# A change to a kernel

A Trainium2 kernel in raw Bass. Each change is traced through the code before it is run; then its result is given, and at the end why.

## The inputs

From the reference program:

~~~python
kernel_name = 'mk_prb_d2_jaxref_r8_fa9b73'
~~~

The reference program's inputs, by name, type and shape:

~~~text
L0_attn_x: float32 [4, 1024, 128]
L0_attn_Wqkv: float32 [128, 384]
L0_attn_bqkv: float32 [384]
L0_attn_Wout: float32 [128, 128]
L0_attn_bout: float32 [128]
L0_ffn_wqkv: float32 [24, 128]
L0_ffn_w1: float32 [8, 704, 128]
L0_ffn_w2: float32 [8, 128, 352]
L1_attn_W_in: float32 [128, 512]
L1_attn_conv_k: float32 [4, 128, 256]
L1_attn_conv_b: float32 [256]
L1_attn_W_x: float32 [256, 96]
L1_attn_W_dt: float32 [64, 256]
L1_attn_b_dt: float32 [256]
L1_attn_A_log: float32 [256, 16]
L1_attn_D: float32 [256]
L1_attn_W_out: float32 [256, 128]
L1_ffn_w_gate: float32 [352, 128]
L1_ffn_w_up: float32 [352, 128]
L1_ffn_w_down: float32 [128, 352]
~~~

## The kernel

This version passes the check below. Parts that the changes do not touch are left out, as marked.

~~~python
from contextlib import ExitStack
import numpy as np
import concourse.bass as bass
from concourse import mybir
F32 = mybir.dt.float32
BF16 = mybir.dt.bfloat16
I32 = mybir.dt.int32
U32 = mybir.dt.uint32
ALU = mybir.AluOpType
ACT = mybir.ActivationFunctionType
AX = mybir.AxisListType
P = 128
B, N = 4, 1024
TILES = N // P
HALF = N // 2
HEADS, DH = 16, 8
BAND = 64
NPAD = N + 2 * BAND
SETS = 4
# ... lines 20 to 25 stand in the diff
R_VALID = 9 * DH
# ... lines 27 to 29 left out
def program(nc, x, Wqkv, bqkv, Wout, bout, wr, w1, w2, W_in, conv_k, conv_b, W_x, W_dt, b_dt, A_log, Dp, W_out,
            w_gate, w_up, w_down, out):
# ... lines 32 to 44 stand in the diff
        win_s = sb("win_s", [P, 2 * DI])
# ... lines 46 to 53 left out
        ident = sb("ident", [P, P])
# ... lines 55 to 62 left out
        bdt_s = sb("bdt_s", [P, 2])
# ... lines 64 to 69 stand in the diff
        x1 = sb("x1", [P, TILES, P])
        xq = sb("xq", [P, TILES, P])
        xnT = sb("xnT", [P, NPAD])
# ... lines 73 to 79 stand in the diff
        du = sb("du", [P, 2, N])
# ... lines 81 to 88 stand in the diff
            hc = [[sb(f"hc{g}{j}", [P, HALF], F32, sec) for j in range(2)] for g in range(2)]
            y = [sb(f"y{g}", [P, HALF], F32, sec) for g in range(2)]
        with ExitStack() as sec:
# ... lines 92 to 101 left out
            hb = sb("hb", [P, TILES, F], F32, sec)
            tq = sb("tq", [P, 2 * F], F32, sec)
            hqT = [sb(f"hqT{i}", [P, 3, P], F32, sec) for i in range(2)]
# ... lines 105 to 113 stand in the diff
            std = [sb(f"std{k}", [P, TILES], F32, sec) for k in range(2)]
            rstd = [sb(f"rstd{k}", [P, TILES], F32, sec) for k in range(2)]
            xs = [sb(f"xs{g}", [P, TAPS - 1 + N], F32, sec) for g in range(2)]
# ... lines 117 to 123 left out
            rt = sb("rt", [P, TILES, 3 * EXPERTS], F32, sec)
            pr = sb("pr", [P, TILES, EXPERTS, EXPERTS], F32, sec)
            r64 = [sb(f"r64_{i}", [P, TILES, EXPERTS], F32, sec) for i in range(3)]
# ... lines 127 to 139 stand in the diff
            tw = sb("tw", [P, 6 * P], F32, sec)
# ... lines 141 to 146 left out
        def bank(i, n=1):
            return ps[:, i:i + n, :].rearrange("p a b -> p (a b)")
# ... lines 149 to 154 stand in the diff
        def settle(eng):
            eng.sem_inc(S["settled"], 1)
# ... lines 157 to 160 left out
        def sections(eng, M, T, C):
# ... lines 162 to 168 left out
                    barrier(eng, 5 + 3 * b1 + k)
# ... lines 170 to 175 stand in the diff
            return S[("dBu0_r", "dBu1_r")[g]], nth("dBu0_r", w * NST + n_)
# ... lines 177 to 193 left out
        def _(sp):
            for e in range(EXPERTS):
# ... lines 196 to 199 left out
                sp.dma_start(d[0:96, 2, :], w1[e, 256:F, :]).then_inc(S["st_in"][e % STAGES], 16)
# ... lines 201 to 206 stand in the diff
                k3 = ks[s]
                sp.dma_start(qs[s][R_VALID:R_VALID + 1, :, :], ones_row[0:1, 0:HPS * N].rearrange("o (h t) -> o h t", h=HPS)).then_inc(S["rowdma"], 16)
# ... lines 209 to 243 left out
            def load_b(b1, t):
                tb, n_ = divmod(t, NST)
                w = b1 * 2 + tb
                for g in range(2):
                    sp.wait_ge(*product_made(w, n_ - RING, g))
# ... lines 249 to 266 stand in the diff
                for s in range(SETS):
# ... lines 268 to 294 left out
        def _(pool):
            n = 0
            def c(ins):
                nonlocal n
                n += 1
                ins.then_inc(S["cst"], 1)
                pool.wait_ge(S["cst"], n)
            c(pool.memset(ident[:, :], 0.0))
            c(pool.affine_select(out=ident[:, :], in_=ident[:, :], compare_op=ALU.not_equal, fill=1.0, base=0,
                                 pattern=[[-1, P]], channel_multiplier=1))
            c(pool.tensor_copy(identb[:, :], ident[:, :]))
            c(pool.memset(mask_q[:, :], 0.0))
            c(pool.affine_select(out=mask_q[:, :], in_=mask_q[:, :], compare_op=ALU.is_ge, fill=NEG, base=0,
                                 pattern=[[1, 2 * P]], channel_multiplier=-1))
            c(pool.affine_select(out=mask_q[:, :], in_=mask_q[:, :], compare_op=ALU.is_ge, fill=NEG, base=2 * BAND,
                                 pattern=[[-1, 2 * P]], channel_multiplier=1))
            c(pool.memset(mask_k[:, :], 0.0))
            c(pool.affine_select(out=mask_k[:, 0:P], in_=mask_k[:, 0:P], compare_op=ALU.is_ge, fill=NEG, base=0,
                                 pattern=[[-1, P]], channel_multiplier=1))
            c(pool.affine_select(out=mask_k[:, P:2 * P], in_=mask_k[:, P:2 * P], compare_op=ALU.is_ge, fill=NEG, base=0,
                                 pattern=[[1, P]], channel_multiplier=-1))
            c(pool.memset(zerob[:, :], 0.0))
# ... lines 317 to 322 stand in the diff
                                     pattern=[[-1, 2 * NST]], channel_multiplier=1))
            c(pool.memset(wout_s[:, :, :], 0.0))
# ... lines 325 to 330 stand in the diff
            pool.memset(ones_row[:, :], 1.0).then_inc(S["rowset"], 1)
# ... lines 332 to 334 left out
            pool.memset(r3[:, :, BAND + N:NPAD], NEG).then_inc(S["rowset"], 1)
            for name, k in CREDIT.items():
                pool.sem_inc(S[name], k)
            def C(b0, b1):
                if b1 is not None:
                    pool.tensor_copy(x1[:, :, :], x0[:, :, :]).then_inc(S["x1_r"], 1)
                    pool.wait_ge(S["x1_r"], b1 + 1)
                if b0 is not None:
                    for a in range(2):
                        pool.wait_ge(S["hi_r"], b0 * 2 + a + 1)
                        pool.tensor_tensor(rest[:, :], full[:, :], part[:, 0, :], ALU.subtract).then_inc(S["rest1_r"], 1)
# ... lines 346 to 351 stand in the diff
                def add(t, g):
                    tb, n_ = divmod(t, NST)
# ... lines 354 to 374 left out
                for e in range(2 * EXPERTS):
# ... lines 376 to 379 left out
                    for g in range(2):
                        if e:
                            add(2 * e, g)
                        make(2 * e + 2, g)
# ... lines 384 to 389 stand in the diff
# ... lines 390 to 404 left out
        def _(act):
# ... lines 406 to 431 left out
            act.activation(A_s[:, :, :], al_s[:, :, :], ACT.Exp).then_inc(S["a_neg"], 1)
            for e in range(EXPERTS):
                for k in range(3):
# ... lines 435 to 444 stand in the diff
            act.mul(wdT[:, 0:2, :], bank(0)[:, 0:256].rearrange("p (c h) -> p c h", c=2), 0.5)
            act.mul(wdT[0:96, 2, :], bank(0)[0:96, 256:384], 0.5).then_inc(S["wg_c"], 1)
            act.copy(wrT[:, :], bank(1)[:, 0:24]).then_inc(S["wg_c"], 1)
            def C(b0, b1):
# ... lines 449 to 469 left out
                for g in range(2):
# ... lines 471 to 473 left out
                    if b0 is not None and g == 0:
# ... lines 475 to 477 left out
                        act.activation(pr[:, :, :, :], pr[:, :, :, :], ACT.Exp).then_inc(S["rexp_o"], 1)
                if b1 is not None:
                    act.wait_ge(S["dbc_p"], b1 * 2 + 1)
# ... lines 481 to 487 stand in the diff
                if b1 is not None:
                    for g in range(2):
                        act.wait_ge(S["z_r"], b1 * 2 + g + 1)
                        act.activation(delta[:, g, :], delta[:, g, :], ACT.Exp).then_inc(S["sp_r"], 1)
                    act.wait_ge(S["dbc_p"], b1 * 2 + 2)
                    act.copy(bc[:, :], bank(0, 2)[0:96, :]).then_inc(S["dbc_r"], 1)
                if b1 is not None:
                    for g in range(2):
# ... lines 496 to 510 stand in the diff
                    tb, n_ = divmod(t, NST)
                    t = (b1 * 2 + tb) * NST + n_
# ... lines 513 to 527 stand in the diff
                    act.wait_ge(S["nmT_p"], nth("nmT_p", v))
                    act.wait_ge(S["mp_out"], v * 16 + 1)
                    act.copy(nmT[:, :], bank(5).bitcast(BF16)[0:3 * HPS, :]).then_inc(S["nmT_r"], 1)
# ... lines 531 to 552 left out
                def gather(s, half):
                    act.wait_ge(S["pv_p"], nth("pv_p", (b0 * SETS + s) * TILES + 4 * half + 3))
                    act.copy(att[:, s, half * HALF:(half + 1) * HALF], bank(4 + half)).then_inc(S["o_c"], 1)
# ... lines 556 to 573 left out
        def _(pe):
# ... lines 575 to 598 left out
            def C(b0, b1):
# ... lines 600 to 652 left out
                if b0 is not None:
# ... lines 654 to 656 left out
                    t.then_inc(S["v_p"], 1)
                    pe.wait_ge(S["full_r"], b0 * 2 + 1)
                if b1 is not None:
                    pe.wait_ge(S["dbc_r"], b1 * 2 + 1)
                    for g in range(2):
# ... lines 662 to 667 stand in the diff
                        for g in range(2):
                            t = pe.matmul(bank(h)[0:96, :], wbc_in[:, g, :, :].rearrange("p r c -> p (r c)"), u[:, g, h * HALF:(h + 1) * HALF],
# ... lines 670 to 700 stand in the diff
                    tb, n_ = divmod(t, NST)
                    t = (b1 * 2 + tb) * NST + n_
                    pe.wait_ge(S["hc_r"], nth("hc_r", 2 * (t - 1) + 1))
                    pe.matmul(bank(4), sel[:, NST + n_:NST + n_ + 1].broadcast_to([96, P]),
                              bcp[:, tb * HALF:(tb + 1) * HALF], start=True, stop=True).then_inc(S["cc_p"], 1)
                def add(t):
# ... lines 707 to 709 left out
                    for g in range(2):
                        pe.wait_ge(S["hc_r"], nth("hc_r", 2 * ((b1 * 2 + tb) * NST + n_) + g))
# ... lines 712 to 739 stand in the diff
                        return
                    pe.wait_ge(S["max_r"], nth("max_r", (b0 * SETS + s) * TILES + i - 2))
# ... lines 742 to 750 left out
                def gate(i):
# ... lines 752 to 766 left out
                def down(i):
                    f = b1 * TILES + i
                    pe.wait_ge(S["hqT_r"], nth("hqT_r", f))
                    pe.wait_ge(S["res_r"], nth("res_r", f - 2))
                    o = bank(6 + i % 2)[:, 0:P]
                    for g in range(2):
                        pe.matmul(o, u[:, g, i * P:(i + 1) * P], wo2_s[:, g, :], start=(g == 0), stop=False)
                    for c, (f0, m) in enumerate(CH):
                        t = pe.matmul(o, hqT[i % 2][0:m, c, :], wdT[0:m, c, :], start=False, stop=(c == 2))
                    t.then_inc(S["dn_p"], 1)
# ... lines 777 to 864 left out
        def _(dve):
# ... lines 866 to 889 left out
            def C(b0, b1):
# ... lines 891 to 934 left out
                if b0 is not None:
                    high_part(0)
                    dve.wait_ge(S["rt_p"], b0 + 1)
                    dve.tensor_copy(rt[:, :, :], bank(0)[:, 0:TILES * 24].rearrange("p (i c) -> p i c", i=TILES)).then_inc(S["rt_r"], 1)
# ... lines 939 to 961 left out
                    settle(dve)
                    for i in range(TILES):
# ... lines 964 to 983 stand in the diff
                        dve.tensor_tensor(vaug[:, 4 * k:4 * k + 4, :, 0:DH], bank(6 + k).rearrange("p (j h c) -> p j h c", j=4, h=HEADS),
                                          bv3.broadcast_to([P, 4, HEADS, DH]), ALU.add).then_inc(S["v_r"], 1)
                if b1 is not None:
# ... lines 987 to 992 stand in the diff
# ... lines 993 to 1004 left out
                if b0 is not None:
                    dve.wait_ge(S["x0_in"], b0 + 1)
                    dve.wait_ge(S["v_r"], b0 * 3 + 3)
# ... lines 1008 to 1011 left out
# ... lines 1012 to 1040 stand in the diff
                    dve.wait_ge(S["carry_r"], b1 * (4 * NST + 1) + 1 + (2 * t - 1 + g if t else 0))
                    tb, n_ = divmod(t, NST)
                    t = (b1 * 2 + tb) * NST + n_
                    dve.wait_ge(S["dA_r"], 2 * t + g + 1)
                    dve.wait_ge(*product_made(b1 * 2 + tb, n_, g))
                    dve.tensor_tensor_scan(hs[g][:, :], decay_bank(g), dBu[g][n_ % 2][:, :], carry[:, g, n_:n_ + 1],
                                           ALU.mult, ALU.add).then_inc(S["h_s"], 1)
                def times_c(t, g):
                    if b1 is None:
                        return
                    tb, n_ = divmod(t, NST)
                    t = (b1 * 2 + tb) * NST + n_
                    dve.wait_ge(S["h_s"], nth("h_s", 2 * t + g))
                    dve.wait_ge(S["cc_p"], t + 1)
                    k = (b1 * 2 + tb) * (NST - 1) + max(n_ - 2, 1) - 1 if n_ >= 2 else (b1 * 2 + tb - 1) * (NST - 1) + NST - 3 + n_
                    dve.wait_ge(S["y_r"], nth("y_r", 2 * k + g))
                    dve.tensor_tensor(hc[g][n_ % 2][:, :], hs[g][:, :], bank(4), ALU.mult).then_inc(S["hc_r"], 1)
                    dve.tensor_copy(carry[:, g, n_:n_ + 1], hs[g][:, HALF - 1:HALF]).then_inc(S["carry_r"], 1)
                def finish(tb):
                    if b1 is None:
                        return
                    w = b1 * 2 + tb
                    dve.wait_ge(S["y_r"], nth("y_r", 2 * (w + 1) * (NST - 1) - 1))
                    for g in range(2):
                        uh = u[:, g, tb * HALF:(tb + 1) * HALF]
                        dve.scalar_tensor_tensor(out=uh, in0=uh, scalar=D_s[:, g:g + 1], in1=y[g][:, :] if b0 is not None else bank(2 * tb + g), op0=ALU.mult, op1=ALU.add)\
# ... lines 1067 to 1101 stand in the diff
                def maxima(s, i):
                    if b0 is None:
                        return
                    dve.wait_ge(S["s1_p"], (b0 * SETS + s) * TILES + i + 1)
# ... lines 1106 to 1120 left out
                            dve.tensor_tensor(res[:, i, :], x1[:, i, :], bank(6 + i % 2)[:, 0:P], ALU.add).then_inc(S["res_r"], 1)
# ... lines 1122 to 1133 left out
                    dve.tensor_tensor(nmp[:, :, 2, :], nmr[:, :, :], nmp[:, :, 1, :], ALU.subtract).then_inc(S["nm_lo"], 1)
# ... lines 1135 to 1161 left out
                for s in (0, 2):
                    first_pass(s)
                    split_max(s)
                    first_pass(s + 1)
# ... lines 1166 to 1171 stand in the diff
                        xa = x0[:, 4 * h:4 * h + 4, :]
                        dve.tensor_tensor(xa, xa, bank(6 + h).rearrange("p (i d) -> p i d", i=4), ALU.add).then_inc(S["x0_r"], 1)
                    dve.wait_ge(S["x0_r"], b0 * 2 + 2)
# ... lines 1175 to 1186 stand in the diff
    "q_round", "den_r", "g_p", "a_p", "cc_p", "settled", "section", "h_s", "st_tr", "rowset",
    "pad", "rowdma", "stack_in", "x_in", "hi_r", "mid_r", "lo_r", "b_out", "part_out", "nmT_r", "mp_out", "mp_in", "pv_p",
    "res_r", "o_out", "cst", "x1_r", "rest1_r", "hc_r", "yy_r", "y_r", "q_over", "q_done", "w_in", "a_neg",
# ... lines 1190 to 1196 stand in the diff
        'L1_attn_W_in', 'L1_attn_conv_k', 'L1_attn_conv_b', 'L1_attn_W_x', 'L1_attn_W_dt', 'L1_attn_b_dt', 'L1_attn_A_log',
# ... lines 1198 to 1211 left out
~~~

## The check

Each version is built for the chip and then run in the instruction-level simulator with its race detector on. The run must end, and the outputs must be finite and agree with the reference within bounds. A version can fail by a data race, a semaphore race, a deadlock, NaN or inf, wrong values, a read of memory that it has not written, or a refusal by the build. The simulator fills memory that was never written with NaN and refuses most reads of bytes that still belong to an earlier tile.

## Change 1, to the kernel above

~~~diff
--- before.py
+++ after.py
@@ -20,6 +20,13 @@
 HPS = HEADS // SETS
 EXPERTS, F = 8, 352
 CH = [(0, 128), (128, 128), (256, 96)]
+FP = 3 * P
+NBLK = 2 * N // P + EXPERTS - 1
+GRP = 4
+NGRP = (NBLK + GRP - 1) // GRP
+SLOTS = NGRP * GRP * P
+WRING = 4
+WROW = 2 * FP + 3 * P
 DI, NST, DTR, TAPS = 256, 16, 64, 4
 BLK = 16
 NEG = -1.0e30
@@ -32,13 +39,14 @@
     parts_d = nc.dram_tensor("parts_d", [2, 3, P, N], BF16, kind="Internal").ap()
     maxp_d = nc.dram_tensor("maxp_d", [3 * HPS, N], BF16, kind="Internal").ap()
     b_d = nc.dram_tensor("b_d", [NST, N], F32, kind="Internal").ap()
+    we_d = nc.dram_tensor("we_d", [EXPERTS, P, WROW], F32, kind="Internal").ap()
+    xs_d = nc.dram_tensor("xs_d", [SLOTS, P], F32, kind="Internal").ap()
+    ys_d = nc.dram_tensor("ys_d", [SLOTS, P], F32, kind="Internal").ap()
     with ExitStack() as ctx:
         def sb(name, shape, dt=F32, where=ctx):
             return where.enter_context(nc.sbuf_tensor(name, shape, dt))
         def sem(name):
             return ctx.enter_context(nc.semaphore(name))
-        w1T = sb("w1T", [P, EXPERTS, 2 * F])
-        w2T = sb("w2T", [P, EXPERTS, 3, P])
         wqkv_s = sb("wqkv_s", [P, 3 * P])
         wout_s = sb("wout_s", [P, SETS, P])
         wrT = sb("wrT", [P, 3 * EXPERTS])
@@ -64,6 +72,10 @@
         D_s = sb("D_s", [P, 2])
         A_s = sb("A_s", [P, 2, NST])
         iota8 = sb("iota8", [P, EXPERTS])
+        iota_b = sb("iota_b", [1, NBLK])
+        ones8 = sb("ones8", [P, EXPERTS])
+        before = sb("before", [P, P], BF16)
+        ones_b = sb("ones_b", [P, P], BF16)
         eps_s = sb("eps_s", [P, 1])
         one_s = sb("one_s", [P, 1])
         x0 = sb("x0", [P, TILES, P])
@@ -73,7 +85,10 @@
         qs = [sb(f"qs{s}", [P, HPS, N], BF16) for s in range(2)]
         ks = [sb(f"ks{s}", [P, HPS, NPAD], BF16) for s in range(2)]
         vaug = sb("vaug", [P, TILES + 1, HEADS, DH + 1])
-        score = sb("score", [P, TILES, EXPERTS])
+        xn0 = sb("xn0", [P, TILES, P])
+        pwt = sb("pwt", [P, 2, TILES])
+        slot_i = sb("slot_i", [P, 2, TILES], U32)
+        ei = sb("ei", [1, NBLK], I32)
         sres = sb("sres", [P, 2, N])
         u = sb("u", [P, 2, N])
         delta = sb("delta", [P, 2, N])
@@ -81,8 +96,12 @@
         bcp = sb("bcp", [96, N], BF16)
         carry = sb("carry", [P, 2, NST])
         with ExitStack() as sec:
-            sa = [sb(f"sa{i}", [P, HALF], F32, sec) for i in range(4)]
-            hT = [sb(f"hT{i}", [P, 3, HALF], F32, sec) for i in range(2)]
+            sa = [sb(f"sa{i}", [P, FP], F32, sec) for i in range(2)]
+            hT = [sb(f"hT{i}", [P, FP], F32, sec) for i in range(2)]
+            wb = [sb(f"wb{i}", [P, WROW], F32, sec) for i in range(WRING)]
+            xsb = [sb(f"xsb{i}", [P, GRP, P], F32, sec) for i in range(2)]
+            xT = [sb(f"xT{i}", [P, GRP * P], F32, sec) for i in range(2)]
+            ysb = [sb(f"ysb{i}", [P, GRP, P], F32, sec) for i in range(2)]
             bs = [sb(f"bs{i}", [P, HALF], F32, sec) for i in range(RING)]
             dBu = [[sb(f"dBu{g}{j}", [P, HALF], F32, sec) for j in range(2)] for g in range(2)]
             hs = [sb(f"hs{g}", [P, HALF], F32, sec) for g in range(2)]
@@ -105,9 +124,10 @@
             amax = sb("amax", [P, 4, 2 * F // BLK], F32, sec)
             rinv = sb("rinv", [P, 4, 2 * F // BLK], F32, sec)
             res = sb("res", [P, TILES, P], F32, sec)
+            yg = sb("yg", [P, 2, TILES, P], F32, sec)
         with ExitStack() as sec:
             x_in = sb("x_in", [P, TILES, P], F32, sec)
-            xn = [sb(f"xn{k}", [P, TILES, P], F32, sec) for k in range(2)]
+            xn = [xn0, sb("xn1", [P, TILES, P], F32, sec)]
             xnT1 = sb("xnT1", [P, N], F32, sec)
             stats = sb("stats", [P, TILES, 6], F32, sec)
             mv = [sb(f"mv{k}", [P, TILES, 2], F32, sec) for k in range(2)]
@@ -127,13 +147,23 @@
             top = sb("top", [P, TILES, 8], F32, sec)
             topi = sb("topi", [P, TILES, 8], U32, sec)
             topf = sb("topf", [P, TILES, 8], F32, sec)
-            pw = [sb(f"pw{i}", [P, TILES], F32, sec) for i in range(3)]
-            eqs = sb("eqs", [P, TILES, EXPERTS], F32, sec)
+            pw = sb("pw", [P, TILES], F32, sec)
+            chosen = [sb(f"chosen{k}", [P, TILES, EXPERTS], F32, sec) for k in range(2)]
+            either = sb("either", [P, TILES, EXPERTS], BF16, sec)
+            place = sb("place", [P, TILES, EXPERTS], F32, sec)
+            nblk = sb("nblk", [P, EXPERTS], F32, sec)
+            upto = sb("upto", [P, EXPERTS], F32, sec)
+            base = sb("base", [P, EXPERTS], F32, sec)
+            slot_f = sb("slot_f", [P, 2, TILES], F32, sec)
+            past = sb("past", [1, NBLK, EXPERTS], F32, sec)
+            ei_f = sb("ei_f", [1, NBLK], F32, sec)
             amx = sb("amx", [P, TILES * P // BLK], F32, sec)
             rix = sb("rix", [P, TILES * P // BLK], F32, sec)
         with ExitStack() as sec:
             st1 = [sb(f"st1_{i}", [P, 6, P], F32, sec) for i in range(STAGES)]
             st2 = [sb(f"st2_{i}", [P, F], F32, sec) for i in range(STAGES)]
+            wst = sb("wst", [P, EXPERTS, WROW], F32, sec)
+            zz = sb("zz", [P, GRP, P], F32, sec)
             stg_s = sb("stg_s", [P, 6, P], F32, sec)
             std_s = sb("std_s", [P, F], F32, sec)
             wr_s = sb("wr_s", [3 * EXPERTS, P], F32, sec)
@@ -149,6 +179,9 @@
         S = {name: sem(name) for name in SIGNALS}
         S["st_in"] = [sem(f"st_in{i}") for i in range(STAGES)]
         S["b_in"] = [sem(f"b_in{i}") for i in range(RING)]
+        S["wb_in"] = [sem(f"wb_in{i}") for i in range(WRING)]
+        S["xs_in"] = [sem(f"xs_in{i}") for i in range(2)]
+        S["ys_out"] = [sem(f"ys_out{i}") for i in range(2)]
         block = ctx.enter_context(nc.Block())
         def nth(name, k):
             return k + 1 + CREDIT.get(name, 0)
@@ -170,6 +203,10 @@
             for k, section in enumerate((C, M, T)):
                 section(None, B - 1)
                 barrier(eng, 2 + 3 * B + k)
+        def blocks_at(e):
+            return range((NBLK * e + 15) // 16, (NBLK * (e + 1) + 15) // 16)
+        def loads_of(r):
+            return len(range(r, NBLK, WRING))
         def decay_bank(g):
             return bank((5, 7)[g])
         def product_made(w, n_, g):
@@ -201,6 +238,14 @@
                 sp.dma_start(d[:, 3:5, :], w1[e, F:F + 256, :].rearrange("(c p) d -> p c d", p=P)).then_inc(S["st_in"][e % STAGES], 16)
                 sp.dma_start(d[0:96, 5, :], w1[e, F + 256:2 * F, :]).then_inc(S["st_in"][e % STAGES], 16)
                 sp.dma_start(st2[e % STAGES][:, :], w2[e]).then_inc(S["st_in"][e % STAGES], 16)
+            sp.wait_ge(S["wpad"], 4)
+            for e in range(EXPERTS):
+                sp.wait_ge(S["st_cp"], 3 * e + 3)
+                sp.dma_start(we_d[e], wst[:, e, :]).then_inc(S["we_out"], 16)
+            for g in range(NGRP):
+                sp.dma_start(xs_d[g * GRP * P:(g + 1) * GRP * P, :].rearrange("(s p) d -> p s d", p=P), zz[:, :, :]).then_inc(S["xz"], 16)
+            sp.wait_ge(S["we_out"], 16 * EXPERTS)
+            sp.wait_ge(S["xz"], 16 * NGRP)
             sp.wait_ge(S["rowset"], 3)
             sp.wait_ge(S["pad"], 2)
             for s in range(2):
@@ -249,18 +294,57 @@
                     settle(sp)
                 sp.dma_start(bs[n_ % RING][:, :], b_d[n_:n_ + 1, tb * HALF:(tb + 1) * HALF].broadcast_to([P, HALF]))\
                     .then_inc(S["b_in"][n_ % RING], 16)
+            def load_weights(b0, j):
+                if j >= WRING:
+                    sp.wait_ge(S["dn_b"], b0 * NBLK + j - WRING + 1)
+                    settle(sp)
+                e = sp.value_load(ei[0:1, j:j + 1], min_val=0, max_val=EXPERTS - 1)
+                sp.dma_start(wb[j % WRING][:, :], we_d[bass.ds(e, 1), :, :].rearrange("o p c -> p (o c)")).then_inc(S["wb_in"][j % WRING], 16)
+            def load_rows(b0, g):
+                if g >= 2:
+                    sp.wait_ge(S["xt_p"], b0 * NGRP + g - 1)
+                    settle(sp)
+                sp.dma_start(xsb[g % 2][:, :, :], xs_d[g * GRP * P:(g + 1) * GRP * P, :].rearrange("(s p) d -> p s d", p=P))\
+                    .then_inc(S["xs_in"][g % 2], 16)
+            def store_rows(b0, g):
+                sp.wait_ge(S["ym_r"], b0 * NGRP + g + 1)
+                settle(sp)
+                sp.dma_start(ys_d[g * GRP * P:(g + 1) * GRP * P, :].rearrange("(s p) d -> p s d", p=P), ysb[g % 2][:, :, :])\
+                    .then_inc(S["ys_out"][g % 2], 16)
             def M(b0, b1):
                 if b1 is not None:
                     for t in range(RING):
                         load_b(b1, t)
                 if b0 is not None:
+                    sp.wait_ge(S["ei_r"], b0 + 1)
+                    settle(sp)
+                    for j in range(WRING):
+                        load_weights(b0, j)
+                    sp.wait_ge(S["sc_out"], b0 * 256 + 256)
+                    settle(sp)
+                    for g in range(2):
+                        load_rows(b0, g)
                     for s in range(2):
                         for a in range(2):
                             stack(a, s)
-                if b1 is not None:
-                    for t in range(RING, 2 * NST):
-                        load_b(b1, t)
-                if b0 is not None:
+                for e in range(16):
+                    if b1 is not None:
+                        for t in (2 * e, 2 * e + 1):
+                            if t + RING < 2 * NST:
+                                load_b(b1, t + RING)
+                    if b0 is not None:
+                        for j in blocks_at(e):
+                            if j + WRING < NBLK:
+                                load_weights(b0, j + WRING)
+                            if j % GRP == 0 and j // GRP + 2 < NGRP:
+                                load_rows(b0, j // GRP + 2)
+                            if j % GRP == 2 and j > GRP:
+                                store_rows(b0, j // GRP - 1)
+                if b0 is not None:
+                    store_rows(b0, NGRP - 1)
+                    for r in range(2):
+                        sp.wait_ge(S["ys_out"][r], (b0 + 1) * 16 * (NGRP // 2))
+                        settle(sp)
                     sp.wait_ge(S["stack_in"], b0 * 16 * 72 + 16 * 36)
                     settle(sp)
             def T(b0, b1):
@@ -317,6 +401,11 @@
             c(pool.memset(eps_s[:, :], 1e-5))
             c(pool.memset(one_s[:, :], 1.0))
             c(pool.iota(iota8[:, :], pattern=[[1, EXPERTS]], base=0, channel_multiplier=0, allow_small_or_imprecise_dtypes=True))
+            c(pool.iota(iota_b[:, :], pattern=[[1, NBLK]], base=0, channel_multiplier=0, allow_small_or_imprecise_dtypes=True))
+            c(pool.memset(ones8[:, :], 1.0))
+            c(pool.memset(ones_b[:, :], 1.0))
+            c(pool.affine_select(out=before[:, :], in_=ones_b[:, :], compare_op=ALU.is_gt, fill=0.0, base=0,
+                                 pattern=[[1, P]], channel_multiplier=-1))
             c(pool.memset(sel[:, :], 0.0))
             for j in range(3):
                 c(pool.affine_select(out=sel[:, :], in_=sel[:, :], compare_op=ALU.not_equal, fill=1.0, base=-32 * j,
@@ -325,6 +414,13 @@
             c(pool.memset(xnT[:, :], 0.0))
             c(pool.memset(vaug[:, :, :, DH:DH + 1], 1.0))
             assert n == N_CST
+            pool.memset(wst[:, :, F:FP], 0.0).then_inc(S["wpad"], 1)
+            pool.memset(wst[:, :, FP + F:2 * FP], 0.0).then_inc(S["wpad"], 1)
+            pool.wait_ge(S["wpad"], 2)
+            pool.memset(wst[96:P, :, WROW - P:WROW], 0.0).then_inc(S["wpad"], 1)
+            pool.wait_ge(S["wpad"], 3)
+            pool.memset(zz[:, :, :], 0.0).then_inc(S["wpad"], 1)
+            pool.wait_ge(S["wpad"], 4)
             for s in range(2):
                 pool.memset(ks[s][:, :, :], 0.0).then_inc(S["pad"], 1)
             pool.memset(rows[:, :], 0.0).then_inc(S["rowset"], 1)
@@ -346,6 +442,12 @@
                         pool.wait_ge(S["mid_r"], b0 * 2 + a + 1)
                         pool.tensor_tensor(part[:, 2, :], rest[:, :], part[:, 1, :], ALU.subtract).then_inc(S["lo_r"], 1)
                     pool.wait_ge(S["lo_r"], b0 * 2 + 2)
+                    pool.wait_ge(S["slot_r"], b0 + 1)
+                    settle(pool)
+                    for k in range(2):
+                        for i in range(TILES):
+                            pool.indirect_dma_start(out=xs_d, out_offset=bass.IndirectOffsetOnAxis(ap=slot_i[:, k, i:i + 1], axis=0),
+                                                    in_=xn0[:, i, :], in_offset=None).then_inc(S["sc_out"], 16)
             def M(b0, b1):
                 if b1 is None:
                     return
@@ -384,6 +486,11 @@
                 for g in range(2):
                     add(2 * NST - 1, g)
             def T(b0, b1):
+                if b0 is not None:
+                    for k in range(2):
+                        for i in range(TILES):
+                            pool.indirect_dma_start(out=yg[:, k, i, :], out_offset=None, in_=ys_d,
+                                                    in_offset=bass.IndirectOffsetOnAxis(ap=slot_i[:, k, i:i + 1], axis=0)).then_inc(S["yg_in"], 16)
                 if b1 is None:
                     return
                 quarters = [hb[:, 2 * k:2 * k + 2, :].rearrange("p i d -> p (i d)") for k in range(4)]
@@ -435,10 +542,10 @@
                     act.wait_ge(S["st_tr"], 9 * e + 3 * k + 3)
                     o = bank(3 * (e % 2) + k)
                     if k < 2:
-                        act.copy(w1T[:, e, k * F:(k + 1) * F], o[:, 0:F]).then_inc(S["st_cp"], 1)
+                        act.copy(wst[:, e, k * FP:k * FP + F], o[:, 0:F]).then_inc(S["st_cp"], 1)
                     else:
-                        act.copy(w2T[:, e, 0:2, :], o[:, 0:2 * P].rearrange("p (c h) -> p c h", c=2))
-                        act.copy(w2T[0:96, e, 2, :], o[0:96, 2 * P:3 * P]).then_inc(S["st_cp"], 1)
+                        act.copy(wst[:, e, 2 * FP:2 * FP + 2 * P], o[:, 0:2 * P])
+                        act.copy(wst[0:96, e, 2 * FP + 2 * P:WROW], o[0:96, 2 * P:3 * P]).then_inc(S["st_cp"], 1)
             act.wait_ge(S["wg_t"], 7)
             act.copy(wguT[:, :], ps[:, 6:8, 0:F]).then_inc(S["wg_c"], 1)
             act.wait_ge(S["wg_t"], 10)
@@ -481,7 +588,7 @@
                     act.copy(dtr[:, :], bank(4, 2)[0:DTR, :]).then_inc(S["dbc_r"], 1)
                 if b0 is not None:
                     act.wait_ge(S["two_i"], b0 + 1)
-                    act.activation(pw[0][:, :], pw[0][:, :], ACT.Exp).then_inc(S["two_o"], 1)
+                    act.activation(pw[:, :], pw[:, :], ACT.Exp).then_inc(S["two_o"], 1)
                     act.wait_ge(S["qk_p"], b0 * 2 + 2)
                     act.wait_ge(S["part_out"], b0 * 32 + 16)
                     act.activation(full[:, :], bank(0, 2), ACT.Identity, bias=bqk[:, 1:2]).then_inc(S["full_r"], 1)
@@ -496,15 +603,22 @@
                         act.wait_ge(S["sp_r"], b1 * 4 + g + 1)
                         act.activation(delta[:, g, :], delta[:, g, :], ACT.Ln, bias=one_s[:, :]).then_inc(S["sp_r"], 1)
             def M(b0, b1):
-                def silu(k):
-                    if b0 is None or k >= 6 * EXPERTS:
-                        return
-                    tb, k = divmod(k, 24)
-                    v = (b0 * 2 + tb) * 24 + k
-                    m = CH[k % 3][1]
+                def silu(j):
+                    v = b0 * NBLK + j
                     act.wait_ge(S["a_p"], v + 1)
-                    act.wait_ge(S["h_r"], nth("h_r", v - 4))
-                    act.activation(sa[k % 4][0:m, :], bank(k % 2)[0:m, :], ACT.Silu).then_inc(S["sa_r"], 1)
+                    if j >= 2:
+                        act.wait_ge(S["h_r"], v - 1)
+                    act.activation(sa[j % 2][:, :], bank(j % 2)[:, 0:FP], ACT.Silu).then_inc(S["sa_r"], 1)
+                def rows_turned(g):
+                    act.wait_ge(S["xt_p"], b0 * NGRP + g + 1)
+                    if g >= 2:
+                        act.wait_ge(S["g_p"], b0 * NBLK + GRP * (g - 1))
+                    act.copy(xT[g % 2][:, :], bank(6)).then_inc(S["xT_r"], 1)
+                def rows_done(g):
+                    act.wait_ge(S["dn_b"], b0 * NBLK + min(GRP * (g + 1), NBLK))
+                    if g >= 2:
+                        act.wait_ge(S["ys_out"][g % 2], (b0 * (NGRP // 2) + g // 2) * 16)
+                    act.copy(ysb[g % 2][:, :, :], bank(3).rearrange("p (s d) -> p s d", s=GRP)).then_inc(S["ym_r"], 1)
                 def decay(t, g):
                     if b1 is None:
                         return
@@ -513,15 +627,23 @@
                     act.wait_ge(S["h_s"], nth("h_s", 2 * (t - 1) + g))
                     act.activation(decay_bank(g), delta[:, g, tb * HALF:(tb + 1) * HALF], ACT.Exp,
                                    scale=A_s[:, g, n_:n_ + 1]).then_inc(S["dA_r"], 1)
-                silu(0)
                 decay(0, 0)
                 decay(0, 1)
-                for e in range(2 * EXPERTS):
-                    for k in range(3 * e + 1, 3 * e + 4):
-                        silu(k)
+                if b0 is not None:
+                    rows_turned(0)
+                for e in range(16):
+                    if b0 is not None:
+                        for j in blocks_at(e):
+                            silu(j)
+                            if j % GRP == 2 and j // GRP + 1 < NGRP:
+                                rows_turned(j // GRP + 1)
+                            if j % GRP == 1 and j > GRP:
+                                rows_done(j // GRP - 1)
                     for n_ in range(2 * e + 1, min(2 * e + 3, 2 * NST)):
                         decay(n_, 0)
                         decay(n_, 1)
+                if b0 is not None:
+                    rows_done(NGRP - 1)
             def T(b0, b1):
                 def minus_max(s):
                     v = b0 * SETS + s
@@ -662,6 +784,16 @@
                         for h in range(2):
                             t = pe.matmul(bank(4 - 2 * g + h), wdt_s[:, g * P:(g + 1) * P], dtr[:, h * HALF:(h + 1) * HALF], start=True, stop=True)
                         t.then_inc(S["dt_p"], 1)
+                if b0 is not None:
+                    pe.wait_ge(S["m_r"], b0 + 1)
+                    pe.wait_ge(S["v_r"], b0 * 3 + 3)
+                    o = bank(6)[:, 0:(TILES + 1) * EXPERTS].rearrange("p (i e) -> p i e", e=EXPERTS)
+                    pe.matmul(o[:, 0:TILES, :], before[:, :], either[:, :, :], start=True, stop=False, skip_group_check=True)
+                    for i in range(TILES):
+                        t = pe.matmul(o[:, i + 1:, :], ones_b[:, :], either[:, i:i + 1, :].broadcast_to([P, TILES - i, EXPERTS]),
+                                      start=False, stop=(i == TILES - 1), skip_group_check=True)
+                    t.then_inc(S["rk_p"], 1)
+                if b1 is not None:
                     if b0 is not None:
                         pe.wait_ge(S["full_r"], b0 * 2 + 2)
                     for h in range(2):
@@ -670,31 +802,46 @@
                                           start=(g == 0), stop=(g == 1))
                     t.then_inc(S["dbc_p"], 1)
             def M(b0, b1):
-                def up(k, gate):
-                    if b0 is None or k >= 6 * EXPERTS:
-                        return
-                    tb, k = divmod(k, 24)
-                    v = (b0 * 2 + tb) * 24 + k
-                    f0, m = CH[k % 3]
+                def turn_rows(g):
+                    pe.wait_ge(S["xs_in"][g % 2], (b0 * (NGRP // 2) + g // 2 + 1) * 16)
+                    if g:
+                        pe.wait_ge(S["xT_r"], b0 * NGRP + g)
+                    for k in range(GRP):
+                        t = pe.transpose(bank(6)[:, k * P:(k + 1) * P], xsb[g % 2][:, k, :], ident[:, :])
+                    t.then_inc(S["xt_p"], 1)
+                def up(j, gate):
+                    v = b0 * NBLK + j
                     if gate:
-                        pe.wait_ge(S["h_r"], nth("h_r", v - 2))
+                        if j:
+                            pe.wait_ge(S["h_r"], v)
                     else:
-                        pe.wait_ge(S["sa_r"], nth("sa_r", v - 2))
-                    pe.matmul(bank((2, 6)[k % 2] if gate else k % 2)[0:m, :], w1T[:, k // 3, gate * F + f0:gate * F + f0 + m],
-                              xnT[:, BAND + tb * HALF:BAND + (tb + 1) * HALF], start=True, stop=True).then_inc(S["g_p" if gate else "a_p"], 1)
-                def down(e, s):
-                    if b0 is None:
-                        return
-                    tb, e = divmod(e, EXPERTS)
-                    v = (b0 * 2 + tb) * EXPERTS + e
-                    if s == 0:
-                        pe.wait_ge(S["h_r"], nth("h_r", 3 * v + 2))
-                        pe.wait_ge(S["o_r"], nth("o_r", v - 1))
-                    for c, (f0, m) in enumerate(CH):
-                        t = pe.matmul(bank(3)[:, s * P:(s + 1) * P], hT[e % 2][0:m, c, s * P:(s + 1) * P],
-                                      w2T[0:m, e, c, :], start=(c == 0), stop=(c == 2))
-                    if s == 3:
-                        t.then_inc(S["o_p"], 1)
+                        pe.wait_ge(S["wb_in"][j % WRING], (b0 * loads_of(j % WRING) + j // WRING + 1) * 16)
+                        pe.wait_ge(S["xT_r"], b0 * NGRP + j // GRP + 1)
+                        if j >= 2:
+                            pe.wait_ge(S["sa_r"], v - 1)
+                    o = bank(2 if gate else j % 2)
+                    for c in range(3):
+                        t = pe.matmul(o[:, c * P:(c + 1) * P], wb[j % WRING][:, gate * FP + c * P:gate * FP + (c + 1) * P],
+                                      xT[j // GRP % 2][:, j % GRP * P:(j % GRP + 1) * P], start=True, stop=True)
+                    t.then_inc(S["g_p" if gate else "a_p"], 1)
+                def down(j):
+                    v = b0 * NBLK + j
+                    pe.wait_ge(S["h_r"], v + 1)
+                    if j % GRP == 0 and j:
+                        pe.wait_ge(S["ym_r"], b0 * NGRP + j // GRP)
+                    for c in range(3):
+                        t = pe.matmul(bank(3)[:, j % GRP * P:(j % GRP + 1) * P], hT[j % 2][:, c * P:(c + 1) * P],
+                                      wb[j % WRING][:, 2 * FP + c * P:2 * FP + (c + 1) * P], start=(c == 0), stop=(c == 2))
+                    t.then_inc(S["dn_b"], 1)
+                def block(j):
+                    if j == 0:
+                        turn_rows(0)
+                    if j % GRP == 2 and j // GRP + 1 < NGRP:
+                        turn_rows(j // GRP + 1)
+                    up(j, 0)
+                    if j:
+                        down(j - 1)
+                    up(j, 1)
                 def spread_c(t):
                     if b1 is None:
                         return
@@ -712,28 +859,19 @@
                         m = pe.matmul(bank(2 * tb + g), ident[:, :], hc[g][n_ % 2][:, :], start=(n_ == 0), stop=(n_ == NST - 1))
                         if n_:
                             m.then_inc(S["y_r"], 1)
-                for k in range(3):
-                    up(k, 0)
-                for e in range(2 * EXPERTS):
-                    up(3 * e, 1)
+                for e in range(16):
                     spread_c(2 * e)
                     add(2 * e - 1)
-                    up(3 * e + 3, 0)
-                    if e:
-                        down(e - 1, 0)
-                        down(e - 1, 1)
-                    up(3 * e + 1, 1)
+                    todo = blocks_at(e) if b0 is not None else ()
+                    if todo:
+                        block(todo[0])
                     spread_c(2 * e + 1)
                     add(2 * e)
-                    up(3 * e + 2, 1)
-                    if e:
-                        down(e - 1, 2)
-                        down(e - 1, 3)
-                    up(3 * e + 4, 0)
-                    up(3 * e + 5, 0)
+                    for j in todo[1:]:
+                        block(j)
                 add(2 * NST - 1)
-                for s in range(4):
-                    down(2 * EXPERTS - 1, s)
+                if b0 is not None:
+                    down(NBLK - 1)
             def T(b0, b1):
                 def scores_q(s, i):
                     if b0 is None:
@@ -964,20 +1102,18 @@
                         t = dve.max_index(topi[:, i, :], top[:, i, :], num[:, i, :])
                     link0(t)
                     link0(dve.tensor_copy(topf[:, :, :], topi[:, :, :]))
-                    dve.tensor_tensor(pw[0][:, :], top[:, :, 1], top[:, :, 0], ALU.subtract).then_inc(S["two_i"], 1)
+                    dve.tensor_tensor(pw[:, :], top[:, :, 1], top[:, :, 0], ALU.subtract).then_inc(S["two_i"], 1)
                 if b0 is not None:
                     high_part(1)
                     dve.wait_ge(S["two_o"], b0 + 1)
-                    link0(dve.tensor_scalar(pw[1][:, :], pw[0][:, :], 1.0, None, ALU.add))
-                    link0(dve.reciprocal(pw[1][:, :], pw[1][:, :]))
-                    link0(dve.tensor_tensor(pw[2][:, :], pw[0][:, :], pw[1][:, :], ALU.mult))
+                    link0(dve.tensor_scalar(pwt[:, 0, :], pw[:, :], 1.0, None, ALU.add))
+                    link0(dve.reciprocal(pwt[:, 0, :], pwt[:, 0, :]))
+                    link0(dve.tensor_tensor(pwt[:, 1, :], pw[:, :], pwt[:, 0, :], ALU.mult))
                     s3 = [P, TILES, EXPERTS]
                     io = iota8[:, :].unsqueeze(1).broadcast_to(s3)
-                    link0(dve.tensor_tensor(score[:, :, :], io, topf[:, :, 0:1].broadcast_to(s3), ALU.is_equal))
-                    link0(dve.tensor_tensor(eqs[:, :, :], io, topf[:, :, 1:2].broadcast_to(s3), ALU.is_equal))
-                    link0(dve.tensor_tensor(score[:, :, :], score[:, :, :], pw[1][:, :].unsqueeze(2).broadcast_to(s3), ALU.mult))
-                    link0(dve.tensor_tensor(eqs[:, :, :], eqs[:, :, :], pw[2][:, :].unsqueeze(2).broadcast_to(s3), ALU.mult))
-                    link0(dve.tensor_tensor(score[:, :, :], score[:, :, :], eqs[:, :, :], ALU.add))
+                    for k in range(2):
+                        link0(dve.tensor_tensor(chosen[k][:, :, :], io, topf[:, :, k:k + 1].broadcast_to(s3), ALU.is_equal))
+                    dve.tensor_tensor(either[:, :, :], chosen[0][:, :, :], chosen[1][:, :, :], ALU.add).then_inc(S["m_r"], 1)
                     middle_part(1)
                     dve.wait_ge(S["v_p"], b0 * 2 + 2)
                     for k in range(2):
@@ -987,6 +1123,25 @@
                     for g in range(2):
                         dve.wait_ge(S["dt_p"], b1 * 2 + g + 1)
                         dve.tensor_scalar(delta[:, g, :], bank(4 - 2 * g, 2), bdt_s[:, g:g + 1], 20.0, ALU.add, ALU.min).then_inc(S["z_r"], 1)
+                if b0 is not None:
+                    dve.wait_ge(S["rk_p"], b0 + 1)
+                    o = bank(6)[:, 0:(TILES + 1) * EXPERTS].rearrange("p (i e) -> p i e", e=EXPERTS)
+                    link0(dve.tensor_scalar(nblk[:, :], o[:, TILES, :], 1.0 / P, 0.5 - 0.5 / P, ALU.mult, ALU.add))
+                    link0(dve.tensor_scalar(nblk[:, :], nblk[:, :], 2.0 ** 23, 2.0 ** 23, ALU.add, ALU.subtract))
+                    link0(dve.tensor_tensor_scan(upto[:, :], ones8[:, :], nblk[:, :], 0.0, ALU.mult, ALU.add))
+                    link0(dve.tensor_tensor(base[:, :], upto[:, :], nblk[:, :], ALU.subtract))
+                    link0(dve.scalar_tensor_tensor(out=place[:, :, :], in0=base[:, :].unsqueeze(1).broadcast_to(s3), scalar=float(P),
+                                                   in1=o[:, 0:TILES, :], op0=ALU.mult, op1=ALU.add))
+                    for k in range(2):
+                        link0(dve.tensor_tensor(chosen[k][:, :, :], chosen[k][:, :, :], place[:, :, :], ALU.mult))
+                        link0(dve.tensor_reduce(slot_f[:, k, :], chosen[k][:, :, :], AX.X, ALU.add))
+                    dve.tensor_copy(slot_i[:, :, :], slot_f[:, :, :]).then_inc(S["slot_r"], 1)
+                    sb_ = [1, NBLK, EXPERTS]
+                    link0(dve.tensor_tensor(past[:, :, :], upto[0:1, :].unsqueeze(1).broadcast_to(sb_),
+                                            iota_b[:, :].unsqueeze(2).broadcast_to(sb_), ALU.is_le))
+                    link0(dve.tensor_reduce(ei_f[:, :], past[:, :, :], AX.X, ALU.add))
+                    link0(dve.tensor_scalar(ei_f[:, :], ei_f[:, :], float(EXPERTS - 1), None, ALU.min))
+                    dve.tensor_copy(ei[:, :], ei_f[:, :]).then_inc(S["ei_r"], 1)
                 if b1 is not None:
                     bcr = tqx[0:96, :]
                     dve.wait_ge(S["dbc_r"], b1 * 2 + 2)
@@ -1012,29 +1167,13 @@
             def M(b0, b1):
                 if b1 is not None:
                     dve.memset(carry[:, :, :], 0.0).then_inc(S["carry_r"], 1)
-                def times_g(k):
-                    if b0 is None:
-                        return
-                    tb, k = divmod(k, 24)
-                    v = (b0 * 2 + tb) * 24 + k
-                    e, m = k // 3, CH[k % 3][1]
-                    dve.wait_ge(S["sa_r"], nth("sa_r", v))
+                def times_g(j):
+                    v = b0 * NBLK + j
+                    dve.wait_ge(S["sa_r"], v + 1)
                     dve.wait_ge(S["g_p"], v + 1)
-                    if k % 3 == 0 and tb * EXPERTS + e >= 2:
-                        dve.wait_ge(S["o_p"], (b0 * 2 + tb) * EXPERTS + e - 1)
-                    dve.tensor_tensor(hT[e % 2][0:m, k % 3, :], sa[k % 4][0:m, :], bank((2, 6)[k % 2])[0:m, :], ALU.mult).then_inc(S["h_r"], 1)
-                def gather(e):
-                    if b0 is None:
-                        return
-                    tb, e = divmod(e, EXPERTS)
-                    v = (b0 * 2 + tb) * EXPERTS + e
-                    dve.wait_ge(S["o_p"], v + 1)
-                    dve.wait_ge(S["o_r"], nth("o_r", v - 1))
-                    for s in range(4):
-                        xa = x0[:, tb * 4 + s, :]
-                        t = dve.scalar_tensor_tensor(out=xa, in0=bank(3)[:, s * P:(s + 1) * P],
-                                                     scalar=score[:, tb * 4 + s, e:e + 1], in1=xa, op0=ALU.mult, op1=ALU.add)
-                    t.then_inc(S["o_r"], 1)
+                    if j >= 2:
+                        dve.wait_ge(S["dn_b"], v - 1)
+                    dve.tensor_tensor(hT[j % 2][:, :], sa[j % 2][:, :], bank(2)[:, 0:FP], ALU.mult).then_inc(S["h_r"], 1)
                 def scan(t, g):
                     if b1 is None:
                         return
@@ -1067,35 +1206,20 @@
                             .then_inc(S["yy_r"], 1)
                         dve.wait_ge(S["yy_r"], nth("yy_r", w * 2 + g))
                         dve.tensor_tensor(uh, uh, sres[:, g, tb * HALF:(tb + 1) * HALF], ALU.mult).then_inc(S["yg_r"], 1)
-                for e in range(2 * EXPERTS):
-                    if b0 is None:
-                        for t in (2 * e, 2 * e + 1):
-                            for g in range(2):
-                                scan(t, g)
-                                times_c(t, g)
-                        if e == EXPERTS:
-                            finish(0)
-                        continue
-                    scan(2 * e, 0)
-                    if e >= 2:
-                        gather(e - 2)
-                    scan(2 * e, 1)
-                    times_c(2 * e, 0)
-                    times_g(3 * e)
-                    times_c(2 * e, 1)
-                    times_g(3 * e + 1)
-                    scan(2 * e + 1, 0)
-                    scan(2 * e + 1, 1)
-                    times_c(2 * e + 1, 0)
-                    times_g(3 * e + 2)
-                    times_c(2 * e + 1, 1)
-                    if e == EXPERTS:
+                for e in range(16):
+                    todo = blocks_at(e) if b0 is not None else ()
+                    for t, mine in ((2 * e, todo[:1]), (2 * e + 1, todo[1:])):
+                        scan(t, 0)
+                        scan(t, 1)
+                        times_c(t, 0)
+                        for j in mine:
+                            times_g(j)
+                        times_c(t, 1)
+                    if e == 8:
                         finish(0)
-                gather(2 * EXPERTS - 2)
                 finish(1)
-                gather(2 * EXPERTS - 1)
-                if b0 is not None:
-                    dve.wait_ge(S["o_r"], nth("o_r", b0 * 2 * EXPERTS + 2 * EXPERTS - 1))
+                if b0 is not None:
+                    dve.wait_ge(S["h_r"], b0 * NBLK + NBLK)
                 if b1 is not None:
                     dve.wait_ge(S["yg_r"], nth("yg_r", b1 * 4 + 3))
             def T(b0, b1):
@@ -1166,6 +1290,14 @@
                     split_max(s + 1)
                     second_pass(s)
                     second_pass(s + 1)
+                    if s == 0 and b0 is not None:
+                        dve.wait_ge(S["yg_in"], b0 * 256 + 256)
+                        for k in range(2):
+                            for i in range(TILES):
+                                t = dve.scalar_tensor_tensor(out=x0[:, i, :], in0=yg[:, k, i, :], scalar=pwt[:, k, i:i + 1],
+                                                             in1=x0[:, i, :], op0=ALU.mult, op1=ALU.add)
+                            t.then_inc(S["o_r"], 1)
+                            dve.wait_ge(S["o_r"], b0 * 2 + k + 1)
                 if b0 is not None:
                     for h in range(2):
                         dve.wait_ge(S["wo_p"], b0 * 2 + h + 1)
@@ -1175,12 +1307,12 @@
             sections(dve, M, T, C)
 N_W = 26
 STAGES = 6
-N_CST = 20
+N_CST = 24
 RING = 4
-N_LINK0 = 20
+N_LINK0 = 29
 N_LINK1 = 17
 CREDIT = {"pv_p": 2, "p_r": 2, "max_r": 2, "att_r": 2, "o_c": 2, "nmT_p": 1, "nmT_r": 1, "mp_out": 1, "xqT_r": 2, "gu_p": 2, "tgg_r": 2, "q_done": 2, "hb_r": 2,
-          "hqT_r": 2, "dn_p": 2, "res_r": 2, "sa_r": 2, "h_r": 4, "o_r": 1, "hc_r": 4, "y_r": 4, "yy_r": 2,
+          "hqT_r": 2, "dn_p": 2, "res_r": 2, "hc_r": 4, "y_r": 4, "yy_r": 2,
           "yg_r": 2, "dBu0_r": 4, "dBu1_r": 4, "h_s": 4}
 SIGNALS = (
     "std0_r", "std1_r", "xn0_r", "xn1_r", "link0", "link1", "dBu0_r", "dBu1_r", "ln0", "ln1", "q_scale",
@@ -1190,7 +1322,8 @@
     "st_cp", "wg_t", "wg_c", "xnT1_p", "xnT1_r", "in_p", "in_r", "xnT_p", "xnT_r", "conv_p", "u_r", "qk_p",
     "full_r", "rexp_i", "rexp_o", "dbc_p", "dbc_r", "two_i", "two_o", "z_r", "sp_r", "h_r", "sa_r", "dA_r",
     "nmT_p", "s2_p", "p_r", "xqT_p", "gu_p", "xqT_r", "gt_p", "hb_r", "tg_r", "hqT_p", "dn_p", "hqT_r", "o_c",
-    "q_w", "xs_pad", "rt_p", "v_p", "rt_r", "v_r", "dt_p", "o_r", "o_p", "max_r", "s1_p", "tgg_r", "nm_lo",
+    "q_w", "xs_pad", "rt_p", "v_p", "rt_r", "v_r", "dt_p", "o_r", "wpad", "we_out", "xz", "m_r", "rk_p", "slot_r", "ei_r", "sc_out", "yg_in",
+    "xt_p", "xT_r", "dn_b", "ym_r", "max_r", "s1_p", "tgg_r", "nm_lo",
     "att_r", "wo_p", "stz", "x0_in", "dl_r", "du_r", "carry_r", "yg_r", "nm_hi", "nm_rest", "nm_mid", "x0_r",
 )
 _INS = ['L0_attn_x', 'L0_attn_Wqkv', 'L0_attn_bqkv', 'L0_attn_Wout', 'L0_attn_bout', 'L0_ffn_wqkv', 'L0_ffn_w1', 'L0_ffn_w2',
~~~

### Trace

**Step 1, the hunks in order.**
- Constants: FP=384, NBLK=2·1024/128+7=23, GRP=4, NGRP=6, SLOTS=3072, WRING=4, WROW=1152.
- DRAM `we_d`, `xs_d`, `ys_d` are added; `w1T`, `w2T` and `score` go; `iota_b`, `ones8`, `before`, `ones_b`, `xn0`, `pwt`, `slot_i`, `ei` come.
- M section: smaller `sa`/`hT`, new `wb`, `xsb`, `xT`, `ysb`. T section: `yg`. C section: routing tiles. Setup: `wst`, `zz`.
- Semaphores `wb_in`, `xs_in`, `ys_out` and named ones; `o_p` goes.
- SP writes `we_d`, zeroes `xs_d`, and streams weights and rows in M.
- Pool: four constants, padding memsets, 16 scatters in C, 16 gathers in T.
- ACT: weight copies into `wst`, `silu`, `rows_turned`, `rows_done`.
- PE: rank matmuls in bank 6; blocked `up`/`down` on banks 0–3 and 6.
- DVE: slots in C, `times_g` in M, weighted add in T.
- `N_CST` 24, `N_LINK0` 29, CREDIT loses `sa_r`, `h_r`, `o_r`.

**Step 2, counts.** Four new `c(...)` calls give 20+4=24. For link0, five score steps become two (−3). The slot block adds five (two `nblk`, scan, `base`, `place`), four in the `k` loop and three for `past`, `ei_f`, min: +12. 20+9=29 agrees.

**Step 3, space.** Persistent: −34816 for `w1T`, `w2T`, about +4.7 KiB back. M: −5120−9216+18432+12288 = +16 KiB; T +8 KiB; setup +38912 B. M and T end below the old peak of their own sections; setup ends roughly 9 KiB above its old size. The total cannot be formed, since lines are left out.

**Step 4, padded weights.** Are all columns of `wst` written before `we_d[e]` is stored? ACT writes `[k*FP:k*FP+F]` and the w2 chunks, the last on 0:96. Pool zeroes `F:FP`, `FP+F:2*FP` and partitions 96..127 of the last 128 columns. SP waits `wpad` 4 and `st_cp` 3e+3. Chunk 2 thus yields silu(0)·0=0 in rows 96–127, and w2 is zero there.

**Step 5, ranks.** `before[k,j]` is one where j−k>0, so the first matmul counts earlier tokens in the tile. It has start=True on columns 0..63 of bank 6 and clears the bank's bits. i=0 then adds on tiles 1..7 and overwrites column group 8, whose bits are clear. That follows the accumulate rule of the Trainium skill's PSUM page. Group 8 ends with the total. All integers are exact; `either` is 0 or 1.

**Step 6, slots.** nblk: count 128 gives 1.496, adding 2^23 in fp32 rounds to 1; count 129 gives 1.504, so 2; count 0 gives 0. The Vector page says the arithmetic is fp32 internally. `upto` is inclusive, `base` exclusive, slot = 128·base + rank. Blocks total at most 23. `ei[j]` counts `upto<=j`, clipped to 7. `place` has one PSUM input, which is legal.

**Step 7, bank 6 in C.** Its earlier user is the v evacuation `bank(6 + k)`. PE waits `v_r` b0·3+3, though only two increments per batch are printed. Could the third come after DVE's `rk_p` wait, making a cycle? The line is left out, so this stays open. The rest of the order is sound: PE issues dt before the rank, DVE reaches `m_r` and z_r without `rk_p`, and dbc comes after.

**Step 8, scatter.** Pool waits `slot_r`; 16 DMAs of 16 make 256, and SP waits exactly b0·256+256 before reading `xs_d`. Zeroing finished under `xz` before the setup barrier. Slots are unique across all 16 DMAs, so no row is written twice, as the DMA page asks. `xn0` is now persistent, so the in-flight source survives C. Whether the detector sees only the indexed rows is not printed.

**Step 9, first trips of M.** `blocks_at`: e=0 {0,1}, e=1 {2}, e=2 {3,4}, e=3 {5}, …, e=15 {22}. PE: `turn_rows(0)`, up(0,0), up(0,1). ACT: `rows_turned(0)`, silu(0); silu(1) needs block(1), which PE issues after `spread_c(1)`, needing only times_c of t=0. DVE does that after times_g(0). Then ACT issues decay(1), releasing scan(1). No cycle here.

**Step 10, reuse.** Bank j%2: up(j,0) waits `sa_r` v−1, meaning silu(j−2). Bank 2: `h_r` ≥ v. `hT`: `dn_b` ≥ v−1. `sa`: `h_r` ≥ v−1. Bank 6: `xT_r`. `xT` for g≥2: `g_p` ≥ 4(g−1), all gate matmuls of group g−2. `wb`: dn_b of j−4; loads per slot are 6,6,6,5, matching `loads_of`. Each `wb_in` semaphore has at most one DMA in flight.

**Step 11, middle trip, bank 3.** Does down(4), in block(5), deadlock on `ym_r` 1? up(5,0) precedes it, so silu(5) runs, then ACT reaches `rows_done(0)` at j=5; it needs `dn_b` 4, given by down(3) in block(4). It closes. At j=13 `rows_done(2)` needs `ys_out[0]` once; SP stored group 0 at j=6.

SP's loads: block 8 needs load_weights at j=4, which waits down(4), issued in block 5. Row loads at j=0,4,8,12 fetch groups 2..5.

**Step 12, last trip.** down(22) follows the loop; `rows_done(5)` waits b0·23+23 and copies all of bank 3. Columns 384..511 hold block 19's finite result, already written, and slots from 2944 are never gathered. SP waits 3·16 on both `ys_out` before the barrier.

**Step 13, T.** Gathers read `ys_d` after that barrier; DVE waits `yg_in` 256. k=1 waits `o_r` for k=0, and the `wo_p` addition follows `o_r` b0·2+2. Pool gathers first, with no dependence on DVE in T. No printed wait still names `o_p`.

**Step 14, new operands.** SP executes 92 `value_load` instructions over four batches, traced as 46 calls; whether the builder keeps a register for each call cannot be read here. `ei` is written under `ei_r`, which SP awaits. Queue placement is legal: indirect DMAs go from Pool, plain ones from SP.

**Step 15, weighing.** No printed line yields a certain fault. Left open are the third `v_r` increment, the detector's view of unordered scatters, the register budget and the setup space. The riskiest new access is the scatter into `xs_d` with its later load, closed by `sp.wait_ge(S["sc_out"], b0 * 256 + 256)`. The forecast is a pass, with a race or build refusal as the next likeliest outcomes.

Verdict before the run: it passes the check (chance of passing: 71 in 100).

### Result

The version passed the check. It also gave the right result on a Trainium2 chip.

## Why change 1 passed

A near version failed with a data race:

~~~text
RaceCondition: Serialization hazard (Pool instruction with Q7 core 6 writing SBUF partitions 96-111 then Pool instruction with Q7 core 0 writing SBUF partitions 96-111): the earlier instruction is Pool instruction #31 and engine Pool is only synchronized with Pool instructions through #29 when the current instruction issues; two Q7 cores both reading, or both writing, the same 16 SBUF partitions at the same time can corrupt data and hang the Pool engine (seen on trn2 hardware). Make the Pool engine wait for the earlier instruction's completion before it issues the current one.
Earlier instruction:
[cut]
~~~

From that version to this one:

~~~diff
--- before.py
+++ after.py
@@ -417,6 +417,9 @@
             pool.memset(wst[:, :, F:FP], 0.0).then_inc(S["wpad"], 1)
             pool.memset(wst[:, :, FP + F:2 * FP], 0.0).then_inc(S["wpad"], 1)
+            pool.wait_ge(S["wpad"], 2)
             pool.memset(wst[96:P, :, WROW - P:WROW], 0.0).then_inc(S["wpad"], 1)
+            pool.wait_ge(S["wpad"], 3)
             pool.memset(zz[:, :, :], 0.0).then_inc(S["wpad"], 1)
+            pool.wait_ge(S["wpad"], 4)
             for s in range(2):
                 pool.memset(ks[s][:, :, :], 0.0).then_inc(S["pad"], 1)
~~~

The place most easily broken is the new Pool padding in setup. `wst[96:P, :, WROW - P:WROW]` starts at partition 96, while the memsets around it start at partition 0. The message counts cores from the start partition: core 0 of that memset writes partitions 96-111, which core 6 writes in a start-0 memset.

The GPSIMD page says consecutive Pool instructions are no barrier between cores and asks for a wait on the producer's semaphore. Its worked case is a stale read. The two-writers rule comes from the message: Pool must wait for the earlier instruction before issuing the later.

The near version lacked the three waits. The message names core 6 then core 0, with Pool synchronized only through #29 and the earlier instruction #31. The likely pair is `wst[:, :, FP + F:2 * FP]`, then the partition-96 memset. The columns differ, so byte overlap is not needed.

Here `pool.wait_ge(S["wpad"], 2)` covers both start-0 memsets before it, and `pool.wait_ge(S["wpad"], 3)` orders the reverse case, core 0 then core 6, before `zz`. The latter pair alone was not run. `wpad` 4 is followed by the `ks` memset, also start 0, so this rule alone does not require it there.

The trace in hindsight. Step 4 came nearest: it listed the `wst` memsets and SP's wait on `wpad` 4, but it never asked about Pool's own waits between memsets with different start partitions, so the decisive hazard was never examined. Step 15 named the scatter as the riskiest access instead.

Recounted and sound: 24 constants, 29 links, the `blocks_at` trips, loads 6, 6, 6, 5, and slot 2944.

Step 7's third `v_r` increment and step 3's space total rested on left-out lines; the barrier in step 8 did too. The pass settles for this build and check the open doubts about `v_r`, unordered scatters, the register budget and setup space.

To carry over. When a change adds back-to-back Pool instructions whose operands start at different partitions, map each core from its operand's start, and look for a completion wait wherever two different cores both write the same 16 partitions, even in disjoint columns.
